# A change to a kernel

A Trainium2 kernel in Tile. Each change is traced through the code before it is run; then its result is given, and at the end why.

## The inputs

From the reference program:

~~~python
kernel_name = 'mk_prb_d2_jaxref_r8_37a456'
~~~

The reference program's inputs, by name, type and shape:

~~~text
L0_attn_x: float32 [32, 256, 128]
L0_attn_Wq: float32 [128, 128]
L0_attn_Wk: float32 [128, 128]
L0_attn_Wv: float32 [128, 128]
L0_attn_Wo: float32 [128, 128]
L0_ffn_gate_w: float32 [12, 128]
L0_ffn_expert_bias: float32 [12]
L0_ffn_w1: float32 [8, 256, 128]
L0_ffn_w2: float32 [8, 128, 256]
L1_attn_Wq: float32 [4, 128, 128]
L1_attn_Wk: float32 [4, 128, 128]
L1_attn_Wv: float32 [4, 128, 128]
L1_attn_Wg: float32 [4, 128, 128]
L1_attn_Wo: float32 [4, 128, 128]
L1_attn_W1: float32 [4, 128, 256]
L1_attn_W2: float32 [4, 256, 128]
L1_attn_ln_scale: float32 [128]
L1_attn_ln_bias: float32 [128]
L1_attn_gn_scale: float32 [4, 128]
L1_attn_gn_bias: float32 [4, 128]
L1_ffn_gate_w: float32 [8, 128]
L1_ffn_w_up: float32 [8, 384, 128]
L1_ffn_w_down: float32 [8, 128, 192]
L1_ffn_sg_gate: float32 [192, 128]
L1_ffn_sg_up: float32 [192, 128]
L1_ffn_sg_down: float32 [128, 192]
~~~

## The kernel

This version passes the check below.

~~~python
from contextlib import ExitStack
import numpy as np
import concourse.bass as bass
import concourse.bass_types as bass_types
import concourse.tile as tile
from concourse import mybir
from concourse._compat import with_exitstack
from concourse.masks import make_identity
F32 = mybir.dt.float32
U32 = mybir.dt.uint32
BF16 = mybir.dt.bfloat16
AF = mybir.ActivationFunctionType
ALU = mybir.AluOpType
AX = mybir.AxisListType
PSUM = bass.MemoryType.PSUM
P = 128
TB = 4
NTOK = TB * P
EPS = 1e-5
NEG = -1e30
H0, D0 = 16, 8
E0, EF0 = 12, 8
L1, H1, D1 = 4, 8, 16
E1, HALF = 8, 192
C_ACTIVE, C_EVERY = 4, 10
NCH = 14
NT0 = 40
@with_exitstack
def tile_two_layers(ctx: ExitStack, tc: tile.TileContext, t: dict, out: bass.AP):
    nc = tc.nc
    x = t["x"]
    NB = x.shape[0] // NTOK
    xv = x.rearrange("(b t p) d -> b p t d", t=TB, p=P)
    ov = out.rearrange("(b t p) d -> b p t d", t=TB, p=P)
    perm = ctx.enter_context(tc.tile_pool(name="perm", bufs=1))
    def const(pool, name, eng=None):
        src = t[name]
        dst = pool.tile(list(src.shape), F32, tag=name, name=name)
        (eng or nc.sync).dma_start(dst, src)
        return dst
    ident = perm.tile([P, P], F32, tag="ident", name="ident")
    make_identity(nc, ident)
    mhalf = perm.tile([P, TB * H1], F32, tag="mhalf", name="mhalf")
    nc.gpsimd.memset(mhalf, -0.5)
    NJ = NB * TB
    right = ctx.enter_context(ExitStack())
    xrpool = right.enter_context(tc.tile_pool(name="xrpool", bufs=1, side="right"))
    xres = [xrpool.tile([P, TB, P], F32, tag=f"xres{b}", name=f"xres{b}") for b in range(NB)]
    for b in range(2):
        nc.sync.dma_start(xres[b], xv[b])
    dram = ctx.enter_context(tc.tile_pool(name="dram", bufs=1, space=bass.MemoryType.DRAM))
    xkept = [dram.tile([P, TB, P], F32, tag=f"xkept{b}", name=f"xkept{b}") for b in range(NB)]
    xs = nc.dram_tensor("sorted_in", (NT0 * NTOK, P), F32, kind="Internal").ap()
    ys = nc.dram_tensor("sorted_out", (NT0 * NTOK, P), F32, kind="Internal").ap()
    xs_parts = bass_types.dram_disjoint_views(xs, 2 * NJ)
    rpool = right.enter_context(tc.tile_pool(name="rpool", bufs=1, side="right"))
    l0w = const(rpool, "l0w")
    gate0 = const(rpool, "gate0")
    ebias = const(rpool, "ebias")
    desc0 = const(rpool, "desc0")
    masks = const(perm, "masks")
    def rstd(small, ve, n):
        r = small.tile([P, n], F32, tag=f"rstd{n}", name="rstd")
        nc.gpsimd.tensor_tensor(r, ve, mhalf[:, :n], ALU.pow)
        return r
    def normalise(small, dst, src):
        st = small.tile([P, TB, 6], F32, tag="st", name="st")
        mv = small.tile([P, TB, 2], F32, tag="mv", name="mv")
        for i in range(TB):
            nc.vector.bn_stats(st[:, i, :], src[:, i, :])
        for i in range(TB):
            nc.vector.bn_aggr(mv[:, i, :], st[:, i, :])
        ve = small.tile([P, TB], F32, tag="ve", name="ve")
        nc.vector.tensor_scalar(ve, mv[:, :, 1], EPS, None, ALU.add)
        r = rstd(small, ve, TB)
        for i in range(TB):
            nc.vector.tensor_scalar(
                dst[:, i, :], src[:, i, :], mv[:, i, 0:1], r[:, i : i + 1], ALU.subtract, ALU.mult
            )
    def transposed(psum, src):
        ps = psum.tile([P, NTOK], F32, tag="mm", name="ps_t")
        for i in range(TB):
            nc.tensor.transpose(ps[:, i * P : (i + 1) * P], src[:, i, :], ident)
        return ps
    def top2(small, lg, desc, E, oh, w):
        shape = [P, TB, E]
        def big(name):
            return small.tile(shape, F32, tag=f"{name}{E}", name=name)
        def one(name):
            return small.tile([P, TB], F32, tag=f"{name}_1", name=name)
        def wide(a):
            return a.unsqueeze(2).to_broadcast(shape)
        def first_max(v, tag):
            m, k, p, oh_ = one(f"m{tag}"), big(f"k{tag}"), one(f"p{tag}"), oh[:, :, tag, :]
            nc.vector.tensor_reduce(m, v, AX.X, ALU.max)
            nc.vector.tensor_tensor(k, v, wide(m), ALU.is_equal)
            nc.vector.tensor_tensor(k, k, desc, ALU.mult)
            nc.vector.tensor_reduce(p, k, AX.X, ALU.max)
            nc.vector.tensor_tensor(oh_, desc, wide(p), ALU.is_equal)
            return m, oh_
        m1, oh1 = first_max(lg, 0)
        lg2 = big("lg2")
        nc.vector.scalar_tensor_tensor(lg2, oh1, NEG, lg, ALU.mult, ALU.add)
        m2, _ = first_max(lg2, 1)
        d, ex = one("d"), one("ex")
        nc.vector.tensor_tensor(d, m2, m1, ALU.subtract)
        nc.scalar.activation(ex, d, AF.Exp)
        nc.vector.tensor_scalar(d, ex, 1.0, None, ALU.add)
        nc.vector.reciprocal(w[:, :, 0], d)
        nc.vector.tensor_tensor(w[:, :, 1], ex, w[:, :, 0], ALU.mult)
    def slots(pool, psum, tag, oh, ntile):
        E = EF0
        m = pool.tile([P, NJ, E], F32, tag="m", name="m")
        nc.vector.tensor_tensor(m, oh[:, :, 0, :], oh[:, :, 1, :], ALU.add)
        m_ = m.rearrange("p j e -> p (j e)")
        before = psum.tile([P, NJ, E], F32, tag="mm", name="before")
        nc.tensor.matmul(before.rearrange("p j e -> p (j e)"), lhsT=sortc["below"], rhs=m_, start=True, stop=True)
        total = psum.tile([P, NJ, E], F32, tag="mm", name="total")
        nc.tensor.matmul(total.rearrange("p j e -> p (j e)"), lhsT=sortc["ones"], rhs=m_, start=True, stop=True)
        def running(a, n, bufs):
            k, i = 1, 0
            while k < n:
                b = bufs[i % 2]
                nc.vector.tensor_copy(b[:, :k], a[:, :k])
                nc.vector.tensor_tensor(b[:, k:], a[:, k:], a[:, : n - k], ALU.add)
                a, k, i = b, 2 * k, i + 1
            return a
        tot = pool.tile([P, NJ, E], F32, tag="tot", name="tot")
        nc.vector.tensor_copy(tot, total)
        two = [pool.tile([P, NJ, E], F32, tag=f"run{i}", name="run") for i in range(2)]
        inc = running(tot, NJ, two)
        over = pool.tile([P, E, 16], F32, tag="over", name="over")
        nc.vector.tensor_tensor(
            over, inc[:, NJ - 1, :].unsqueeze(2).to_broadcast([P, E, 16]), sortc["steps"], ALU.is_gt
        )
        need = pool.tile([P, E], F32, tag="need", name="need")
        nc.vector.tensor_reduce(need, over, AX.X, ALU.add)
        ends = running(need, E, [pool.tile([P, E], F32, tag=f"ends{i}", name="ends") for i in range(2)])
        first = pool.tile([P, E], F32, tag="first", name="first")
        nc.vector.tensor_tensor(first, ends, need, ALU.subtract)
        nc.vector.tensor_scalar(first, first, float(NTOK), None, ALU.mult)
        nc.vector.tensor_tensor(inc, inc, tot, ALU.subtract)
        nc.vector.tensor_tensor(inc, before, inc, ALU.add)
        nc.vector.tensor_tensor(inc, inc, first.unsqueeze(1).to_broadcast([P, NJ, E]), ALU.add)
        place = pool.tile([P, NJ, 2, E], F32, tag="place", name="place")
        nc.vector.tensor_tensor(place, oh, inc.unsqueeze(2).to_broadcast([P, NJ, 2, E]), ALU.mult)
        pos = pool.tile([P, NJ, 2], F32, tag="pos", name="pos")
        nc.vector.tensor_reduce(pos, place, AX.X, ALU.add)
        done = pool.tile([P, ntile, E], F32, tag="done", name="done")
        nc.vector.tensor_tensor(
            done, sortc["tiles"], ends.unsqueeze(1).to_broadcast([P, ntile, E]), ALU.is_ge
        )
        row = pool.tile([P, ntile], F32, tag="row", name="row")
        nc.vector.tensor_reduce(row, done, AX.X, ALU.add)
        nc.vector.tensor_scalar(row, row, float(E - 1), float(P), ALU.min, ALU.mult)
        nc.vector.tensor_tensor(row, row, sortc["part"].to_broadcast([P, ntile]), ALU.add)
        rows = perm.tile([P, ntile], U32, tag=f"{tag}_rows", name="rows")
        nc.vector.tensor_copy(rows, row)
        return pos, rows
    def whole(pool, tag, v):
        u = pool.tile(list(v.shape), U32, tag=tag, name=tag)
        nc.vector.tensor_copy(u, v)
        return u
    xpool = ctx.enter_context(tc.tile_pool(name="xpool", bufs=1))
    X = [xpool.tile([P, TB, P], F32, tag=f"X{b}", name=f"X{b}") for b in range(NB)]
    oh0 = rpool.tile([P, NJ, 2, EF0], F32, tag="oh0", name="oh0")
    w0 = rpool.tile([P, NJ, 2], F32, tag="w0", name="w0")
    sortc = {n: const(rpool, n, nc.scalar) for n in ("below", "ones", "steps", "tiles", "part")}
    with ExitStack() as ph:
        apool = ph.enter_context(tc.tile_pool(name="a_const", bufs=1))
        work = ph.enter_context(tc.tile_pool(name="a_work", bufs=2))
        small = ph.enter_context(tc.tile_pool(name="a_small", bufs=3))
        ps_s = ph.enter_context(tc.tile_pool(name="a_ps_s", bufs=3, space=PSUM))
        ps_m = ph.enter_context(tc.tile_pool(name="a_ps_m", bufs=2, space=PSUM))
        cbf = const(apool, "causal")
        kc = const(apool, "kc", nc.scalar)
        qb = const(apool, "qb")
        zero = apool.tile([P, TB * P], F32, tag="zero", name="zero")
        nc.vector.memset(zero, 0.0)
        identb = apool.tile([P, P], BF16, tag="identb", name="identb")
        nc.vector.tensor_copy(identb, ident)
        mask = apool.tile([P, 2, 4, P], BF16, tag="mask", name="mask")
        nc.vector.tensor_copy(mask, cbf.unsqueeze(2).to_broadcast([P, 2, 4, P]))
        vas, mws = [], []
        for i in range(2):
            va = apool.tile([P, TB, H0, 32], F32, tag=f"va{i}", name="va")
            nc.gpsimd.memset(va, 0.0)
            nc.gpsimd.memset(va[:, :, :, D0 : D0 + 1], 1.0)
            vas.append(va)
            mw = apool.tile([P, TB, 2, P], F32, tag=f"mw{i}", name="mw")
            nc.gpsimd.memset(mw, 0.0)
            mws.append(mw)
        def head(gp, c, gg, u):
            return gp * 8 + c * 4 + gg * 2 + u
        def rows(gp, gg):
            return slice(64 * gp + 32 * gg, 64 * gp + 32 * gg + 32)
        def turned(b):
            xnT = work.tile([P, NTOK], F32, tag="xnT", name="xnT", bufs=3)
            nc.scalar.copy(xnT, transposed(ps_m, X[b]))
            return xnT
        def prepare(b):
            if b + 2 < NB:
                nc.sync.dma_start(xres[b + 2], xv[b + 2])
            xn = X[b]
            normalise(small, xn, xres[b])
            yield
            xnT = turned(b)
            yield
            pl = ps_m.tile([P, TB, E0], F32, tag="mm", name="pl")
            for i in range(TB):
                nc.tensor.matmul(
                    pl[:, i, :], lhsT=xnT[:, i * P : (i + 1) * P], rhs=gate0, start=True, stop=True
                )
            lg = small.tile([P, TB, E0], F32, tag="lg", name="lg")
            nc.vector.tensor_tensor(lg, pl, ebias.unsqueeze(1).to_broadcast([P, TB, E0]), ALU.add)
            oh = small.tile([P, TB, 2, E0], F32, tag="oh", name="oh")
            w = small.tile([P, TB, 2], F32, tag="w", name="w")
            top2(small, lg, desc0, E0, oh, w)
            js = slice(b * TB, (b + 1) * TB)
            nc.vector.tensor_copy(oh0[:, js, :, :], oh[:, :, :, 0:EF0])
            nc.vector.tensor_reduce(w0[:, js, :], oh[:, :, :, 0:EF0], AX.X, ALU.add)
            nc.vector.tensor_tensor(w0[:, js, :], w0[:, js, :], w, ALU.mult)
            nc.vector.tensor_tensor(w, w, w0[:, js, :], ALU.subtract)
            wz = small.tile([P, TB], F32, tag="wz", name="wz")
            nc.vector.tensor_reduce(wz, w, AX.X, ALU.add)
            for i in range(TB):
                nc.vector.scalar_tensor_tensor(
                    xres[b][:, i, :], xn[:, i, :], wz[:, i : i + 1], xres[b][:, i, :], ALU.mult, ALU.add
                )
        def masked(ps, which):
            nc.tensor.matmul(
                ps, lhsT=identb, rhs=mask[:, which, : ps.shape[1], :], start=False, stop=True, skip_group_check=True
            )
        def front(b, st):
            xnT = turned(b)
            yield
            qa = work.tile([P, 2, NTOK], F32, tag="qa", name="qa")
            for c in range(2):
                pq = ps_m.tile([P, NTOK], F32, tag="mm", name="pq")
                nc.tensor.matmul(pq, lhsT=l0w[:, c, :], rhs=xnT, start=True, stop=True)
                nc.scalar.activation(qa[:, c, :], pq, AF.Identity, scale=D0 ** -0.5, bias=qb)
                yield
            ka = work.tile([P, 2, 2, NTOK], F32, tag="ka", name="ka")
            for c in range(2):
                pk = ps_m.tile([P, NTOK], F32, tag="mm", name="pk")
                nc.tensor.matmul(pk, lhsT=l0w[:, 2 + c, :], rhs=xnT, start=True, stop=True)
                for u in range(2):
                    nc.vector.scalar_tensor_tensor(
                        ka[:, c, u, :].rearrange("p (s k) -> p s k", s=2),
                        pk.rearrange("p (s k) -> p s k", s=2),
                        masks[:, 6 + u : 7 + u],
                        kc[:, c, u, :].unsqueeze(1).to_broadcast([P, 2, 2 * P]),
                        ALU.mult,
                        ALU.add,
                    )
                yield
            va, mw = vas[b % 2], mws[b % 2]
            pv = ps_m.tile([P, TB, P], F32, tag="mm", name="pv")
            for i in range(TB):
                nc.tensor.matmul(
                    pv[:, i, :], lhsT=xnT[:, i * P : (i + 1) * P], rhs=l0w[:, 4, :], start=True, stop=True
                )
            nc.scalar.copy(va[:, :, :, 0:D0], pv.rearrange("p t (h d) -> p t h d", d=D0))
            yield
            mv = mw.rearrange("p t c (g u r) -> p t g c u r", u=2, r=16)
            q2 = work.tile([P, 2, NTOK], F32, tag="q2", name="q2")
            st[b] = (q2, ka, va)
            def carry(s):
                pm = ps_m.tile([P, 2, 2, P], F32, tag="mm", name="pm")
                for c in range(2):
                    for i in range(2):
                        nc.tensor.transpose(pm[:, c, i, :], mw[:, 2 * s + i, c, :], ident)
                q_ = slice(2 * s * P, 2 * s * P + 2 * P)
                nc.vector.tensor_tensor(
                    q2[:, :, q_], pm.rearrange("p c i n -> p c (i n)"), qa[:, :, q_], ALU.add
                )
            for s in range(2):
                k0 = 2 * s * P
                ps = [ps_s.tile([P, 2, 4, P], F32, tag="s", name="ps0") for _ in range(2)]
                for c in range(2):
                    for gp in range(2):
                        for gg in range(2):
                            r = rows(gp, gg)
                            nc.tensor.matmul(
                                ps[gp][:, gg, 2 * c : 2 * c + 2, :],
                                lhsT=qa[r, c, k0 : k0 + P],
                                rhs=ka[r, c, :, k0 : k0 + P],
                                start=(c == 0),
                                stop=False,
                                skip_group_check=True,
                            )
                for gp in range(2):
                    for gg in range(2):
                        masked(ps[gp][:, gg, :, :], 0)
                    for c in range(2):
                        nc.vector.tensor_reduce(
                            mv[:, 2 * s, 2 * gp : 2 * gp + 2, c, :, 9],
                            ps[gp][:, :, 2 * c : 2 * c + 2, :],
                            AX.X,
                            ALU.max,
                            negate=True,
                        )
                yield
                for c in range(2):
                    ps = [ps_s.tile([P, 2, 2, 2 * P], F32, tag="s", name="ps1") for _ in range(2)]
                    for gp in range(2):
                        for gg in range(2):
                            r = rows(gp, gg)
                            nc.tensor.matmul(
                                ps[gp][:, gg, :, :],
                                lhsT=qa[r, c, k0 + P : k0 + 2 * P],
                                rhs=ka[r, c, :, k0 : k0 + 2 * P],
                                start=True,
                                stop=False,
                                skip_group_check=True,
                            )
                    for gp in range(2):
                        for gg in range(2):
                            masked(ps[gp][:, gg, :, P:], 0)
                        nc.vector.tensor_reduce(
                            mv[:, 2 * s + 1, 2 * gp : 2 * gp + 2, c, :, 9], ps[gp], AX.X, ALU.max, negate=True
                        )
                    yield
                    if s == 1 and c == 0:
                        carry(0)
                        yield
            carry(1)
            yield
        def back(b, st):
            q2, ka, va = st.pop(b)
            def scores(s, c=None):
                q0 = 2 * s * P
                ps = [ps_s.tile([P, 2, 4, P], F32, tag="s", name="pe") for _ in range(2)]
                for n in range(4):
                    for gp in range(2):
                        for gg in range(2):
                            r = rows(gp, gg)
                            if c is None:
                                nc.tensor.matmul(
                                    ps[gp][:, gg, n, :],
                                    lhsT=ka[r, n // 2, n % 2, q0 + P : q0 + 2 * P],
                                    rhs=q2[r, n // 2, q0 + P : q0 + 2 * P],
                                    start=(n == 0),
                                    stop=False,
                                    skip_group_check=True,
                                )
                            elif n < 2:
                                nc.tensor.matmul(
                                    ps[gp][:, gg, 2 * n : 2 * n + 2, :],
                                    lhsT=ka[r, c, n, q0 : q0 + P],
                                    rhs=q2[r, c, q0 : q0 + 2 * P],
                                    start=(n == 0),
                                    stop=False,
                                    skip_group_check=True,
                                )
                es = []
                for gp in range(2):
                    for gg in range(2):
                        masked(ps[gp][:, gg, :, :] if c is None else ps[gp][:, gg, 0::2, :], 1)
                    e = work.tile([P, 2, 4, P], F32, tag="e1" if c is None else "e0", name="e", bufs=4)
                    nc.scalar.activation(e, ps[gp], AF.Exp)
                    es.append(e)
                return es
            def weigh(s, c, e0, e1):
                po = ps_m.tile([P, 2, 2 * P], F32, tag="mm", name="po")
                for gp in range(2):
                    for kb in range(2):
                        for j in range(4):
                            gg, u = divmod(j, 2)
                            nc.tensor.matmul(
                                po[32 * j : 32 * j + 32, gp, kb * P :],
                                lhsT=va[:, 2 * s + kb, head(gp, c, gg, u), :],
                                rhs=e1[gp][:, gg, 2 * c + u, :]
                                if kb
                                else e0[gp][:, gg, 2 * u : 2 * u + 2, :].rearrange("p q n -> p (q n)"),
                                start=(kb == 0 and gp == 0),
                                stop=(kb == 1),
                                skip_group_check=True,
                                tile_position=(0, 32 * j),
                            )
                oT = work.tile([P, 2, 2 * P], F32, tag="ot", name="ot")
                nc.scalar.copy(oT, po)
                return oT
            def divided(c, oT, on):
                pt = ps_m.tile([P, 2, 2, P], F32, tag="mm", name="pt")
                for qt in range(2):
                    for gp in range(2):
                        nc.tensor.transpose(pt[:, qt, gp, :], oT[:, gp, qt * P : (qt + 1) * P], ident)
                pv = pt.rearrange("p q g (j r) -> p q (g j) r", r=32)
                rc = small.tile([P, 2, 8, 1], F32, tag="rc", name="rc")
                nc.vector.reciprocal(rc, pv[:, :, :, D0 : D0 + 1])
                nc.vector.tensor_tensor(
                    on[:, :, c * 64 : c * 64 + 64].rearrange("p q (h d) -> p q h d", d=D0),
                    pv[:, :, :, 0:D0],
                    rc.to_broadcast([P, 2, 8, D0]),
                    ALU.mult,
                )
            def turn(on):
                pt2 = ps_m.tile([P, 2, P], F32, tag="mm", name="pt2")
                for qt in range(2):
                    nc.tensor.transpose(pt2[:, qt, :], on[:, qt, :], ident)
                oo = work.tile([P, 2, P], F32, tag="oo", name="oo")
                nc.scalar.copy(oo, pt2)
                return oo
            def project(s, oo):
                py = ps_m.tile([P, 2, P], F32, tag="mm", name="py")
                for qt in range(2):
                    nc.tensor.matmul(py[:, qt, :], lhsT=oo[:, qt, :], rhs=l0w[:, 5, :], start=True, stop=True)
                dst = xres[b][:, 2 * s : 2 * s + 2, :]
                nc.vector.tensor_tensor(dst, py, dst, ALU.add)
            on = [work.tile([P, 2, P], F32, tag="on", name="on") for _ in range(2)]
            e1 = scores(0)
            yield
            e0 = scores(0, 0)
            yield
            oa = weigh(0, 0, e0, e1)
            yield
            e0 = scores(0, 1)
            yield
            divided(0, oa, on[0])
            yield
            f1 = scores(1)
            yield
            oa = weigh(0, 1, e0, e1)
            yield
            f0 = scores(1, 0)
            yield
            divided(1, oa, on[0])
            yield
            oa = weigh(1, 0, f0, f1)
            yield
            f0 = scores(1, 1)
            yield
            oo = turn(on[0])
            yield
            divided(0, oa, on[1])
            yield
            oa = weigh(1, 1, f0, f1)
            yield
            project(0, oo)
            yield
            divided(1, oa, on[1])
            yield
            yield
            oo = turn(on[1])
            yield
            yield
            project(1, oo)
            yield
        def ahead(b):
            for i in range(3 * b, min(NT0, 3 * b + 3)):
                nc.scalar.dma_start(xs[i * NTOK : (i + 1) * NTOK, :].rearrange("(p i) d -> p (i d)", p=P), zero)
            if b < NB // 2:
                for c in (2 * b + 2, 2 * b + 3):
                    if c < NB:
                        yield from prepare(c)
                        yield
            if b == NB // 2:
                pos, rows0 = slots(apool, ps_m, "s0", oh0, NT0)
                sorted_.append((whole(rpool, "from0", pos), rows0))
                yield
                far = small.tile([P, NJ, 2], F32, tag="far", name="far", bufs=1)
                nc.vector.tensor_reduce(far, oh0, AX.X, ALU.add)
                nc.vector.tensor_scalar(far, far, -float(2**20), float(2**20), ALU.mult, ALU.add)
                nc.vector.tensor_tensor(pos, pos, far, ALU.add)
                sorted_.append(whole(rpool, "to0", pos))
                yield
            if b >= NB // 2:
                n = 2 * NJ // (NB // 2)
                for i in range((b - NB // 2) * n, (b - NB // 2 + 1) * n):
                    j, k = divmod(i, 2)
                    nc.gpsimd.indirect_dma_start(
                        xs_parts[i],
                        bass.IndirectOffsetOnAxis(ap=sorted_[1][:, j, k : k + 1], axis=0),
                        X[j // TB][:, j % TB, :],
                        None,
                        bounds_check=NT0 * NTOK - 1,
                        oob_is_err=False,
                    )
                    yield
        st, sorted_ = {}, []
        for c in range(2):
            for _ in prepare(c):
                pass
        for _ in front(0, st):
            pass
        for b in range(NB):
            runs = [[back(b, st), 20, 0], [ahead(b), 16 if b >= NB // 2 else 8, 0]]
            if b + 1 < NB:
                runs.append([front(b + 1, st), 15, 0])
            while runs:
                r = min(runs, key=lambda r: r[2] / r[1])
                r[2] += 1
                if next(r[0], "end") == "end":
                    runs.remove(r)
    cwpool = ctx.enter_context(tc.tile_pool(name="cwpool", bufs=1))
    w1r = const(cwpool, "w1r")
    w2r = const(cwpool, "w2r")
    wr = const(cwpool, "wr")
    wvt = const(cwpool, "wvt")
    vecs = const(cwpool, "vecs")
    with ExitStack() as ph:
        dpool = ph.enter_context(tc.tile_pool(name="d_const", bufs=1))
        work = ph.enter_context(tc.tile_pool(name="b_work", bufs=3))
        small = ph.enter_context(tc.tile_pool(name="b_small", bufs=3))
        ps_h = ph.enter_context(tc.tile_pool(name="b_ps_h", bufs=2, space=PSUM))
        ps_y = ph.enter_context(tc.tile_pool(name="b_ps_y", bufs=2, space=PSUM))
        ps_m = ph.enter_context(tc.tile_pool(name="b_ps_m", bufs=2, space=PSUM))
        up = const(dpool, "up")
        down = const(dpool, "down")
        gate1 = const(dpool, "gate1")
        desc1 = const(dpool, "desc1")
        from0, rows0 = sorted_[0]
        for n in range(NT0):
            w12 = work.tile([P, 4 * P], F32, tag="w12", name="w12")
            nc.gpsimd.indirect_dma_start(
                w12, None, t["w12"], bass.IndirectOffsetOnAxis(ap=rows0[:, n : n + 1], axis=0)
            )
            xg = work.tile([P, TB, P], F32, tag="xg", name="xg")
            slot = slice(n * NTOK, (n + 1) * NTOK)
            nc.sync.dma_start(xg, xs[slot, :].rearrange("(p i) d -> p i d", p=P))
            xgT = work.tile([P, NTOK], F32, tag="xgT", name="xgT")
            nc.scalar.copy(xgT, transposed(ps_m, xg))
            ph_ = ps_h.tile([P, 2, NTOK], F32, tag="h", name="ph")
            for f in range(2):
                nc.tensor.matmul(ph_[:, f, :], lhsT=w12[:, f * P : (f + 1) * P], rhs=xgT, start=True, stop=True)
            hs = work.tile([P, 2, NTOK], F32, tag="hs", name="hs")
            nc.scalar.activation(hs, ph_, AF.Silu)
            py = ps_y.tile([P, TB, P], F32, tag="y", name="py")
            for i in range(TB):
                for f in range(2):
                    nc.tensor.matmul(
                        py[:, i, :],
                        lhsT=hs[:, f, i * P : (i + 1) * P],
                        rhs=w12[:, (2 + f) * P : (3 + f) * P],
                        start=(f == 0),
                        stop=(f == 1),
                    )
            yg = work.tile([P, TB, P], F32, tag="yg", name="yg")
            nc.vector.tensor_copy(yg, py)
            nc.sync.dma_start(ys[slot, :].rearrange("(p i) d -> p i d", p=P), yg)
        def route(b):
            for i in range(TB):
                j = b * TB + i
                yk = work.tile([P, 2, P], F32, tag="yk", name="yk", bufs=8)
                for k in range(2):
                    nc.gpsimd.indirect_dma_start(
                        yk[:, k, :], None, ys, bass.IndirectOffsetOnAxis(ap=from0[:, j, k : k + 1], axis=0)
                    )
                for k in range(2):
                    nc.vector.scalar_tensor_tensor(
                        xres[b][:, i, :], yk[:, k, :], w0[:, j, k : k + 1], xres[b][:, i, :], ALU.mult, ALU.add
                    )
            normalise(small, X[b], xres[b])
            xnT[b] = work.tile([P, NTOK], F32, tag="xnT", name="xnT", bufs=4)
            nc.scalar.copy(xnT[b], transposed(ps_m, X[b]))
            pl = ps_m.tile([P, TB, E1], F32, tag="mm", name="pl1")
            for i in range(TB):
                nc.tensor.matmul(
                    pl[:, i, :], lhsT=xnT[b][:, i * P : (i + 1) * P], rhs=gate1, start=True, stop=True
                )
            lg = small.tile([P, TB, E1], F32, tag="lg", name="lg1")
            nc.vector.tensor_copy(lg, pl)
            oh = small.tile([P, TB, 2, E1], F32, tag="oh", name="oh1")
            w = small.tile([P, TB, 2], F32, tag="w", name="w1_")
            top2(small, lg, desc1, E1, oh, w)
            nc.vector.tensor_tensor(oh, oh, w.unsqueeze(3).to_broadcast([P, TB, 2, E1]), ALU.mult)
            wb = dpool.tile([P, TB, E1], F32, tag=f"wt1_{b}", name=f"wt1_{b}")
            nc.vector.tensor_tensor(wb, oh[:, :, 0, :], oh[:, :, 1, :], ALU.add)
            wt1.append(wb)
        wt1, xnT = [], {}
        for b in range(2):
            route(b)
        def hidden(b, c):
            pg = ps_h.tile([P, 2, NTOK], F32, tag="h", name="pg")
            for f in range(2):
                nc.tensor.matmul(
                    pg[:, f, :], lhsT=up[:, f, c * P : (c + 1) * P], rhs=xnT[b], start=True, stop=True
                )
            sg = work.tile([P, NTOK], F32, tag="sg", name="sg")
            nc.scalar.activation(sg, pg[:, 0, :], AF.Silu)
            a = work.tile([P, NTOK], F32, tag="a", name="a", bufs=5)
            nc.vector.tensor_tensor(a, sg, pg[:, 1, :], ALU.mult)
            return a
        for b in range(NB):
            chunks = {}
            for e in range(E1 + 1):
                if e == 4 and b + 2 < NB:
                    route(b + 2)
                c0 = e * HALF // P
                for c in (c0, c0 + 1):
                    if c not in chunks:
                        chunks[c] = hidden(b, c)
                py = ps_y.tile([P, TB, P], F32, tag="y", name="py1")
                for i in range(TB):
                    for n in range(2):
                        nc.tensor.matmul(
                            py[:, i, :],
                            lhsT=chunks[c0 + n][:, i * P : (i + 1) * P],
                            rhs=down[:, 2 * e + n, :],
                            start=(n == 0),
                            stop=(n == 1),
                        )
                if e == E1:
                    nc.vector.tensor_tensor(xres[b], py, xres[b], ALU.add)
                    nc.sync.dma_start(xkept[b], xres[b])
                else:
                    for i in range(TB):
                        nc.vector.scalar_tensor_tensor(
                            xres[b][:, i, :], py[:, i, :], wt1[b][:, i, e : e + 1], xres[b][:, i, :], ALU.mult, ALU.add
                        )
    right.close()
    with ExitStack() as ph:
        cpool = ph.enter_context(tc.tile_pool(name="c_const", bufs=1))
        work = ph.enter_context(tc.tile_pool(name="c_work", bufs=2))
        small = ph.enter_context(tc.tile_pool(name="c_small", bufs=4))
        ps_s = ph.enter_context(tc.tile_pool(name="c_ps_s", bufs=2, space=PSUM))
        ps_y = ph.enter_context(tc.tile_pool(name="c_ps_y", bufs=1, space=PSUM))
        ps_m = ph.enter_context(tc.tile_pool(name="c_ps_m", bufs=3, space=PSUM))
        tq = const(cpool, "tq")
        tk = const(cpool, "tk", nc.scalar)
        hm = const(cpool, "hm", nc.scalar)
        causal = const(cpool, "causal01", nc.scalar)
        cm = const(cpool, "cm")
        ln_s, ln_b = vecs[:, 0:1], vecs[:, 1:2]
        wv = cpool.tile([P, L1, P], F32, tag="wv", name="wv")
        for l in range(L1):
            pw = ps_m.tile([P, P], F32, tag="mm", name="pw")
            nc.tensor.matmul(pw, lhsT=wvt[:, l, :], rhs=cm, start=True, stop=True)
            nc.scalar.copy(wv[:, l, :], pw)
        vas = []
        for i in range(C_ACTIVE):
            va = cpool.tile([P, TB, H1, 32], F32, tag=f"cva{i}", name="cva")
            nc.gpsimd.memset(va, 0.0)
            vas.append(va)
        def normed(b):
            st = small.tile([P, TB, 6], F32, tag="st", name="st")
            mv = small.tile([P, TB, 2], F32, tag="mv", name="mv")
            for i in range(TB):
                nc.vector.bn_stats(st[:, i, :], X[b][:, i, :])
            for i in range(TB):
                nc.vector.bn_aggr(mv[:, i, :], st[:, i, :])
            ve = small.tile([P, TB], F32, tag="ve", name="ve")
            nc.scalar.activation(ve, mv[:, :, 1], AF.Copy, bias=EPS)
            r = rstd(small, ve, TB)
            yield
            yield
            xh = work.tile([P, TB, P], F32, tag="xh", name="xh")
            for i in range(TB):
                nc.vector.tensor_scalar(
                    xh[:, i, :], X[b][:, i, :], mv[:, i, 0:1], r[:, i : i + 1], ALU.subtract, ALU.mult
                )
            yield
            xl = work.tile([P, NTOK], F32, tag="xl", name="xl", bufs=3)
            nc.scalar.activation(xl, transposed(ps_m, xh), AF.Identity, scale=ln_s, bias=ln_b)
            yield
            return xl
        def retention(l, b, va):
            xl = yield from normed(b)
            qh = work.tile([P, 2, NTOK], F32, tag="qh", name="qh", bufs=4)
            for c in range(2):
                pq = ps_m.tile([P, 2, 2 * P], F32, tag="mm", name="pq")
                nc.tensor.matmul(
                    pq.rearrange("p s n -> p (s n)"), lhsT=wr[:, l, c, :], rhs=xl, start=True, stop=True
                )
                nc.vector.tensor_tensor(
                    qh[:, c, :].rearrange("p (s n) -> p s n", s=2),
                    pq,
                    tq[:, c, :].unsqueeze(1).to_broadcast([P, 2, 2 * P]),
                    ALU.mult,
                )
                yield
            kt = work.tile([P, TB, H1, 2, D1], F32, tag="kt", name="kt", bufs=3)
            for s in range(2):
                pk = ps_m.tile([P, 2, 2 * P], F32, tag="mm", name="pk")
                for i in range(2):
                    tok = slice((2 * s + i) * P, (2 * s + i + 1) * P)
                    nc.tensor.matmul(
                        pk[:, i, :],
                        lhsT=xl[:, tok],
                        rhs=wr[:, l, 2:4, :].rearrange("p w n -> p (w n)"),
                        start=True,
                        stop=True,
                    )
                r = work.tile([P, 2, 2, P], F32, tag="rk", name="rk")
                nc.vector.tensor_tensor(r, pk.rearrange("p i (w n) -> p i w n", w=2), tk, ALU.mult)
                r = r.rearrange("p i w (h d) -> p i w h d", d=D1)
                kb = kt[:, 2 * s : 2 * s + 2, :, :, :]
                nc.gpsimd.tensor_tensor(kb[:, :, :, 0, :], r[:, :, 0, :, :], r[:, :, 1, :, :], ALU.add)
                nc.scalar.copy(kb[:, :, :, 1, :], kb[:, :, :, 0, :])
                yield
            pv = ps_m.tile([P, TB, P], F32, tag="mm", name="pv")
            for i in range(TB):
                nc.tensor.matmul(
                    pv[:, i, :], lhsT=xl[:, i * P : (i + 1) * P], rhs=wv[:, l, :], start=True, stop=True
                )
            nc.scalar.copy(va[:, :, :, 0:D1], pv.rearrange("p t (h d) -> p t h d", d=D1))
            yield
            gT = work.tile([P, NTOK], F32, tag="gT", name="gT", bufs=4)
            pg = ps_m.tile([P, NTOK], F32, tag="mm", name="pg")
            nc.tensor.matmul(pg, lhsT=wr[:, l, 4, :], rhs=xl, start=True, stop=True)
            nc.scalar.activation(gT, pg, AF.Silu)
            yield
            kh = work.tile([P, 2, NTOK], F32, tag="kh", name="kh", bufs=3)
            for c in range(2):
                ph_ = ps_m.tile([P, TB, P], F32, tag="mm", name="pkh")
                for i in range(TB):
                    nc.tensor.transpose(ph_[:, i, :], kt[:, i, 4 * c : 4 * c + 4, :, :].rearrange("p h w d -> p (h w d)"), ident)
                nc.scalar.copy(kh[:, c, :], ph_.rearrange("p t n -> p (t n)"))
                yield
            pst = ps_m.tile([P, 2, 2, P], F32, tag="mm", name="pst")
            for s in range(2):
                for c in range(2):
                    nc.tensor.matmul(
                        pst[:, s, c, :],
                        lhsT=kt[:, 2 * s, 4 * c : 4 * c + 4, :, :].rearrange("p h w d -> p (h w d)"),
                        rhs=va[:, 2 * s, 4 * c : 4 * c + 4, :].rearrange("p h d -> p (h d)"),
                        start=True,
                        stop=True,
                    )
            st = work.tile([P, 4, P], F32, tag="state", name="state", bufs=3)
            nc.vector.tensor_tensor(
                st, pst.rearrange("p s c n -> p (s c) n"), hm.unsqueeze(1).to_broadcast([P, 4, P]), ALU.mult
            )
            yield
            yt = work.tile([P, TB, P], F32, tag="yt", name="yt")
            for c in range(2):
                pss = [ps_s.tile([P, 2, TB, P], F32, tag="s", name="ps") for _ in range(2)]
                for i in range(TB):
                    tok = slice(i * P, (i + 1) * P)
                    for g in range(4):
                        rows = slice(32 * g, 32 * g + 32)
                        nc.tensor.matmul(
                            pss[g // 2][:, g % 2, i, :],
                            lhsT=kh[rows, c, tok],
                            rhs=qh[rows, c, tok],
                            start=True,
                            stop=True,
                        )
                att = [work.tile([P, 2, TB, P], F32, tag="att", name="att", bufs=4) for _ in range(2)]
                nc.vector.tensor_tensor(
                    att[0].rearrange("p g t n -> p (g t) n"),
                    pss[0].rearrange("p g t n -> p (g t) n"),
                    causal.unsqueeze(1).to_broadcast([P, 2 * TB, P]),
                    ALU.mult,
                )
                nc.scalar.copy(att[1], pss[1])
                nc.gpsimd.affine_select(
                    out=att[1].rearrange("p g t n -> p (g t) n"),
                    in_=att[1].rearrange("p g t n -> p (g t) n"),
                    pattern=[[0, 2 * TB], [1, P]],
                    compare_op=ALU.is_ge,
                    fill=0.0,
                    base=0,
                    channel_multiplier=-1,
                )
                yield
                yield
                py = ps_y.tile([P, TB, P], F32, tag="y", name="py")
                for s in range(2):
                    nc.tensor.matmul(
                        py[:, 2 * s + 1, :],
                        lhsT=st[:, 2 * s + c, :],
                        rhs=qh[:, c, (2 * s + 1) * P : (2 * s + 2) * P],
                        start=(s == 0),
                        stop=False,
                        skip_group_check=True,
                    )
                for i in range(TB):
                    for g in range(4):
                        nc.tensor.matmul(
                            py[32 * g : 32 * g + 32, i, :],
                            lhsT=va[:, i, 4 * c + g, :],
                            rhs=att[g // 2][:, g % 2, i, :],
                            start=False,
                            stop=True,
                            skip_group_check=True,
                            tile_position=(0, 32 * g),
                        )
                yT = work.tile([P, TB, P], F32, tag="yT", name="yT")
                nc.scalar.copy(yT, py)
                yield
                pt = ps_m.tile([P, TB, 4, 32], F32, tag="mm", name="pyt")
                for i in range(TB):
                    nc.tensor.transpose(pt[:, i, :, :].rearrange("p h d -> p (h d)"), yT[:, i, :], ident)
                nc.scalar.copy(
                    yt[:, :, c * 64 : c * 64 + 64].rearrange("p t (h d) -> p t h d", d=D1), pt[:, :, :, 0:D1]
                )
                yield
            NG = TB * H1
            yv = yt.rearrange("p t (h d) -> p (t h) d", d=D1)
            sq = work.tile([P, NG, D1], F32, tag="sq", name="sq")
            nc.scalar.activation(sq, yv, AF.Square)
            va_ = small.tile([P, NG], F32, tag="va", name="va")
            nc.vector.tensor_reduce(va_, sq, AX.X, ALU.add)
            nc.scalar.activation(va_, va_, AF.Copy, scale=1.0 / D1, bias=EPS)
            r = rstd(small, va_, NG)
            yield
            yield
            yn = work.tile([P, TB, P], F32, tag="yn", name="yn")
            nc.gpsimd.tensor_tensor(
                yn.rearrange("p t (h d) -> p (t h) d", d=D1), yv, r.unsqueeze(2).to_broadcast([P, NG, D1]), ALU.mult
            )
            yield
            yield
            z = work.tile([P, NTOK], F32, tag="z", name="z")
            nc.scalar.activation(
                z, transposed(ps_m, yn), AF.Identity, scale=vecs[:, 2 + l : 3 + l], bias=vecs[:, 2 + L1 + l : 3 + L1 + l]
            )
            zg = work.tile([P, NTOK], F32, tag="zg", name="zg")
            nc.gpsimd.tensor_tensor(zg, z, gT, ALU.mult)
            yield
            yield
            po = ps_m.tile([P, TB, P], F32, tag="mm", name="po")
            for i in range(TB):
                nc.tensor.matmul(
                    po[:, i, :], lhsT=zg[:, i * P : (i + 1) * P], rhs=wr[:, l, 5, :], start=True, stop=True
                )
            nc.vector.tensor_tensor(X[b], po, X[b], ALU.add)
            yield
        def feed_forward(l, b):
            xl = yield from normed(b)
            ph_ = ps_s.tile([P, 2, NTOK], F32, tag="s", name="ph")
            for f in range(2):
                nc.tensor.matmul(
                    ph_[:, f, :], lhsT=w1r[:, l, f * P : (f + 1) * P], rhs=xl, start=True, stop=True
                )
            hs = work.tile([P, 2, NTOK], F32, tag="hs", name="hs")
            nc.scalar.activation(hs, ph_, AF.Gelu_apprx_tanh)
            yield
            yield
            py = ps_m.tile([P, TB, P], F32, tag="mm", name="pf")
            for i in range(TB):
                for f in range(2):
                    nc.tensor.matmul(
                        py[:, i, :],
                        lhsT=hs[:, f, i * P : (i + 1) * P],
                        rhs=w2r[:, l, f, :],
                        start=(f == 0),
                        stop=(f == 1),
                    )
            nc.vector.tensor_tensor(X[b], py, X[b], ALU.add)
            yield
        def chain(b):
            for l in range(L1):
                yield from retention(l, b, vas[b % C_ACTIVE])
                yield from feed_forward(l, b)
            o = work.tile([P, TB, P], F32, tag="o", name="o")
            nc.sync.dma_start(o, xkept[b])
            nc.gpsimd.tensor_tensor(o, X[b], o, ALU.add)
            nc.sync.dma_start(ov[b], o)
        todo, active, n = list(range(NB)), [], 0
        while todo or active:
            if todo and len(active) < C_ACTIVE and n >= (NB - len(todo)) * C_EVERY:
                active.append(chain(todo.pop(0)))
            active = [r for r in active if next(r, "end") != "end"]
            n += 1
def _place(h):
    gp, c, gg, u = h // 8, h // 4 % 2, h // 2 % 2, h % 2
    return c, 64 * gp + 32 * gg + 16 * u
def _padded(w):
    out = np.zeros((P, 2, P), w.dtype)
    for h in range(H0):
        c, r = _place(h)
        out[:, c, r : r + D0] = w[:, h * D0 : (h + 1) * D0]
    return out
def _constants():
    f = np.float32
    p, S = np.arange(P), 2 * P
    after = np.where(p[None, :] > p[:, None], NEG, 0.0).astype(f)
    masks = np.stack(
        [(p // D0) % 4 == j for j in range(4)]
        + [(p // D1) % 2 == j for j in range(2)]
        + [(p // 16) % 2 == j for j in range(2)],
        1,
    ).astype(f)
    kc = np.zeros((P, 2, 2, S), f)
    qb = np.zeros((P, 1), f)
    for h in range(H0):
        c, r = _place(h)
        kc[r + D0, c, (r // 16) % 2] = (np.arange(S) - P).astype(f) * f(2.0) ** f(-8.0 * (h + 1) / H0)
        kc[r + D0 + 1, c, (r // 16) % 2] = 1.0
        qb[r + D0] = 1.0
    n = np.arange(S)
    inv = (1.0 / np.power(f(10000.0), np.arange(0, D1, 2, dtype=f) / f(D1))).astype(f)
    ang = (n.astype(f)[:, None] * inv[None, :]).astype(f)[:, np.arange(D1) // 2]
    cos, sin = np.cos(ang), np.where(np.arange(D1) % 2 == 0, -1.0, 1.0) * np.sin(ang)
    gamma = (1.0 - np.exp(np.linspace(np.log(1 / 32), np.log(1 / 64), H1))).astype(f)
    decay = np.exp(n[:, None] * np.log(gamma).astype(np.float64)[None, :])
    tq = np.stack([cos, sin], 1)[:, None] * decay[:, :, None, None]
    tq = tq.reshape(S, 2, P).transpose(2, 1, 0)
    tk = np.stack([cos, -sin], 1)[:, :, None] / decay[:, None, :, None]
    tk = tk.reshape(2, P, 2, P).transpose(1, 0, 2, 3)
    hm = (p[:, None] // 32) == (p[None, :] // 32)
    cm = (p[:, None] == p[None, :]) - ((p[:, None] // D1) == (p[None, :] // D1)) / D1
    return {
        "causal": np.stack([after, after.T], 1),
        "kc": kc,
        "qb": qb,
        "masks": masks,
        "tq": tq.astype(f),
        "tk": tk.astype(f),
        "hm": hm.astype(f),
        "cm": cm.astype(f),
        "below": (p[:, None] < p[None, :]).astype(f),
        "ones": np.ones((P, P), f),
        "steps": np.broadcast_to(np.arange(16, dtype=f) * NTOK, (P, EF0, 16)),
        "tiles": np.broadcast_to(np.arange(NT0, dtype=f)[:, None], (P, NT0, EF0)),
        "part": p[:, None].astype(f),
        "causal01": (p[None, :] >= p[:, None]).astype(f),
        "desc0": np.broadcast_to(np.arange(E0, 0, -1, dtype=f), (P, TB, E0)),
        "desc1": np.broadcast_to(np.arange(E1, 0, -1, dtype=f), (P, TB, E1)),
    }
def kernel(**inputs):
    import concourse.bacc as _bacc
    from concourse.bass_utils import run_bass_kernel_spmd as _run
    a = {k: np.asarray(v) for k, v in inputs.items()}
    x = a["L0_attn_x"]
    n = x.shape[0] * x.shape[1]
    def per_channel(w):
        return w.transpose(2, 0, 1)
    swap = np.arange(P) ^ 1
    wq, wk = a["L1_attn_Wq"], a["L1_attn_Wk"]
    wq2 = np.stack([wq.reshape(L1, P, H1, D1), wq[:, :, swap].reshape(L1, P, H1, D1)], 3).reshape(L1, P, 2 * P)
    wu, wd = a["L1_ffn_w_up"], a["L1_ffn_w_down"]
    up = np.stack(
        [
            np.concatenate([wu[:, :HALF].reshape(-1, P), a["L1_ffn_sg_gate"]]),
            np.concatenate([wu[:, HALF:].reshape(-1, P), a["L1_ffn_sg_up"]]),
        ]
    )
    up = np.concatenate([up, np.zeros((2, NCH * P - up.shape[1], P), up.dtype)], 1)
    down = np.zeros((E1 + 1, 2 * P, P), wd.dtype)
    for e in range(E1 + 1):
        lo = e % 2 * P // 2
        down[e, lo : lo + HALF] = (wd[e] if e < E1 else a["L1_ffn_sg_down"]).T
    wo = a["L0_attn_Wo"].T.reshape(2, 2, 4 * D0, P).transpose(1, 0, 2, 3).reshape(P, P)
    arrays = {
        "x": x.reshape(n, P),
        "l0w": np.concatenate(
            [_padded(a["L0_attn_Wq"].T), _padded(a["L0_attn_Wk"].T), a["L0_attn_Wv"].T[:, None], wo[:, None]], 1
        ),
        "gate0": a["L0_ffn_gate_w"].T,
        "ebias": np.broadcast_to(a["L0_ffn_expert_bias"], (P, E0)),
        "w12": np.concatenate(
            [a["L0_ffn_w1"].transpose(0, 2, 1), a["L0_ffn_w2"].reshape(EF0, P, 2, P).transpose(0, 3, 2, 1).reshape(EF0, P, 2 * P)],
            2,
        ).reshape(EF0 * P, 4 * P),
        "wr": np.stack(
            [wq2[:, :, :P], wq2[:, :, P:], wk, wk[:, :, swap], a["L1_attn_Wg"], a["L1_attn_Wo"]], 1
        ).transpose(2, 0, 1, 3),
        "wvt": a["L1_attn_Wv"].transpose(2, 0, 1),
        "w1r": a["L1_attn_W1"].transpose(1, 0, 2),
        "w2r": a["L1_attn_W2"].reshape(L1, 2, P, P).transpose(2, 0, 1, 3),
        "vecs": np.concatenate(
            [a["L1_attn_ln_scale"][None], a["L1_attn_ln_bias"][None], a["L1_attn_gn_scale"], a["L1_attn_gn_bias"]]
        ).T,
        "gate1": a["L1_ffn_gate_w"].T,
        "up": per_channel(up),
        "down": down.reshape(2 * E1 + 2, P, P).transpose(1, 0, 2),
        **_constants(),
    }
    arrays = {f"in_{k}": np.ascontiguousarray(v) for k, v in arrays.items()}
    nc = _bacc.Bacc("TRN2", target_bir_lowering=False, num_devices=1)
    t = {
        k[3:]: nc.dram_tensor(k, v.shape, mybir.dt.from_np(v.dtype), kind="ExternalInput").ap()
        for k, v in arrays.items()
    }
    out = nc.dram_tensor("out_0", (n, P), F32, kind="ExternalOutput").ap()
    with tile.TileContext(nc) as tc:
        tile_two_layers(tc, t, out)
    r = _run(nc, [arrays], core_ids=[0])
    return r.results[0]["out_0"].reshape(x.shape)
~~~

## The check

Each version is built for the chip and then run in the instruction-level simulator with its race detector on. The run must end, and the outputs must be finite and agree with the reference within bounds. A version can fail by a data race, a semaphore race, a deadlock, NaN or inf, wrong values, a read of memory that it has not written, or a refusal by the build. The simulator fills memory that was never written with NaN and refuses most reads of bytes that still belong to an earlier tile. Tile gives a tile its slot at its first write; tiles of one tag take their slots in the order in which the code first writes them, while other ready work may be reordered; a deadlock over slots is found when the kernel is built.

## Change 1, to the kernel above

~~~diff
--- before.py
+++ after.py
@@ -341,7 +341,7 @@
                                     lhsT=ka[r, n // 2, n % 2, q0 + P : q0 + 2 * P],
                                     rhs=q2[r, n // 2, q0 + P : q0 + 2 * P],
                                     start=(n == 0),
-                                    stop=False,
+                                    stop=True,
                                     skip_group_check=True,
                                 )
                             elif n < 2:
@@ -350,15 +350,19 @@
                                     lhsT=ka[r, c, n, q0 : q0 + P],
                                     rhs=q2[r, c, q0 : q0 + 2 * P],
                                     start=(n == 0),
-                                    stop=False,
+                                    stop=True,
                                     skip_group_check=True,
                                 )
                 es = []
                 for gp in range(2):
-                    for gg in range(2):
-                        masked(ps[gp][:, gg, :, :] if c is None else ps[gp][:, gg, 0::2, :], 1)
                     e = work.tile([P, 2, 4, P], F32, tag="e1" if c is None else "e0", name="e", bufs=4)
                     nc.scalar.activation(e, ps[gp], AF.Exp)
+                    ed = e if c is None else e[:, :, 0::2, :]
+                    nd = 4 if c is None else 2
+                    nc.gpsimd.affine_select(
+                        out=ed, in_=ed, pattern=[[0, 2], [0, nd], [1, P]], compare_op=ALU.is_ge,
+                        fill=0.0, base=0, channel_multiplier=-1,
+                    )
                     es.append(e)
                 return es
             def weigh(s, c, e0, e1):
~~~

### Trace

1. The diff, in order.
 - Hunk 1a: the `c is None` score matmuls in `back` get `stop=True`. They write PSUM tag "s", `[P,2,4,P]`, 2 banks per tile.
 - Hunk 1b: the `n < 2` matmuls get the same `stop=True`.
 - Hunk 2a: the `masked(..., 1)` matmuls after the scores are removed.
 - Hunk 2b: `Exp` now reads unmasked `ps[gp]`. `nc.gpsimd.affine_select` then works in place on `e` (tag "e1") or on `e[:, :, 0::2, :]` (tag "e0"). No tile, pool or semaphore is added.

2. The flags. For gp=0, gg=0, n=0 the start matmul clears one bank, since `ps[gp][:, gg]` is 4·128·4 = 2048 bytes. n=1,2,3 have start=False on other columns, find their bits clear and overwrite. In the `c` form, n=0 writes slots 0:2 and n=1 writes slots 2:4. All four slots are therefore written. The Trainium skill's PSUM page says `last_mm` has no observable effect, so an earlier stop changes no sum. The row groups (gp, gg) use four different banks, which leaves no row-tile collision.

3. Operand legality. GpSimd reads and writes `e`, which is in SBUF, never `ps`. The pattern is `[[0,2],[0,nd],[1,P]]`: for `c is None`, nd=4 matches `[P,2,4,P]`; otherwise nd=2 matches `[P,2,2,P]`. Three free dims and float32 raise no size conflict. Space does not grow.

4. Is the kept half the right one? `_constants` gives `after[p,n]=NEG` for n>p, and `which=1` takes `after.T`, which is NEG for p>n. With an identity lhsT the removed matmul added NEG where key p exceeds query n. The select computes n − p and keeps values ≥ 0. At p=0, n=0 it keeps; at p=127, n=0 it fills 0; at p=127, n=127 it keeps. The triangles agree. In `e0`, slots 0 and 2 are query tile 0 for u=0 and u=1, while slots 1 and 3 are query tile 1 against earlier keys and need no mask. `0::2` picks the right ones.

5. Is the order of accesses kept? Exp writes `e`, the select reads and writes it, then `weigh` reads `e1[gp]` and `e0[gp]` on TensorE. Each goes through the tile, so Tile draws ACT → Pool → PE edges. A Pool core touches only its own partitions here, and consecutive selects use different `e` tiles. Slot rotation of 4 is unchanged: two `e` per call, and reuse waits for the reader in `weigh`. Neither a race nor a slot cycle follows.

6. What does Exp now receive at masked positions? Previously they held about −1e30, giving 0. Now they hold s(key) − max, where `front` took the max with `masked(ps[gp][:, gg, :, :], 0)`, over allowed keys only. Future keys are outside that max, so their exponent is not bounded by 0.

7. Numbers for head 0. `kc[r + D0]` is `(key − 128) · 2^(−8·1/16)`, slope 0.7071, and `qb` puts 1.0 in that row. Query 0 of a segment has only key 0 allowed, so its max is s(0). For key 127 the exponent is 127·0.7071 + q·(k127 − k0) = 89.80 + q·(k127 − k0). Key 126 gives 89.09 plus its own dot difference. Float32 exp exceeds its largest finite value above about 88.72. Key 64 gives 45.3, finite. Head 1 has slope 0.5946 and reaches 75.5, normally finite. In the second key tile, query 128 and key 255 differ by the same 127 positions, though the max there covers 129 keys.

8. Could the dot difference save it? It would have to be below −1.08 for key 127 at query 0 of every segment, and below −0.37 for key 126. The difference changes sign with the data, and there are two segments per batch `b`. Some segment, very probably the first, yields +inf in `e`. The Trainium skill's ScalarE page describes out-of-range handling but gives exp no finite cap below this.

9. Does the inf reach `weigh`? The select replaces p>n by fill 0.0, and every overflowing entry lies there. If this is a true select, inf·0 is not formed, and the sum at column D0 and the output stay finite. The inf nevertheless stands in `e` as the output of `nc.scalar.activation(e, ps[gp], AF.Exp)`, before the select runs. No line clamps the argument.

10. Weighing. Flags, triangle, strides, ordering and slots close. What remains is the Exp over future keys: ALiBi growth to 89.80 passes the float32 limit, so an inf is produced on the way on every schedule. The printed lines do not show whether intermediates are checked for finiteness. If only the outputs count, the values would agree. The forecast is a non-finite value at the first `scores` Exp calls.

Verdict before the run: it produces NaN or inf (chance of passing: 30 in 100).

### Result

The version produced NaN or inf.

~~~text
NonfiniteError: dt.float32@pe_453_set:[[1024, 128], [1, 1024]]_acted has 10 nonfinite elements, 0.00762939453125%
~~~

## Trying a fix

Steps 6, 7 and 9 found it: `pe_453` is a `name="pe"` tile, `_acted` is likely its Exp output, and 10 of its 128 × 1024 elements are nonfinite. The repair must bound the argument before Exp; GpSimd, which cannot read PSUM, leaves that to VectorE.

~~~diff
--- before.py
+++ after.py
@@ -357,5 +357,6 @@
                 for gp in range(2):
                     e = work.tile([P, 2, 4, P], F32, tag="e1" if c is None else "e0", name="e", bufs=4)
-                    nc.scalar.activation(e, ps[gp], AF.Exp)
+                    nc.vector.tensor_scalar(e, ps[gp], 80.0, None, ALU.min)
+                    nc.scalar.activation(e, e, AF.Exp)
                     ed = e if c is None else e[:, :, 0::2, :]
                     nd = 4 if c is None else 2
~~~

Allowed scores have their maximum subtracted, so they stay near or below 0 and a cap of 80 leaves them unchanged. Future keys give at most about 5.5e34, which is finite, and the select then writes 0. No tile is added; the new VectorE write takes the slot of `e` and Tile orders it before Exp. The remaining risk is a fault in the strided select, which the stopped run may have hidden. Chance of passing: 88 in 100.

The patched version passed the check.

The run confirms that no nonfinite value remains and that the outputs agree; the patched version was not run on a chip. The patch cures the fault: Exp never receives more than 80, while allowed scores pass unchanged. The mask matmuls stay out and the select stays. What it gives up is an extra VectorE pass over each `ps[gp]`, and Exp now waits for it.

## Why change 1 failed

The deciding point is that the check tests intermediate results for finiteness, here that of Exp, and not only the outputs. The message shows this: it stops at Exp, before the select could act. Before the change, the `masked(..., 1)` matmuls put the future keys' arguments near -1e30, so Exp gave 0. Chip harm is unclear: a true select would discard the inf before `weigh`, but how it treats inf was not tried on a chip.

The trace in hindsight. The forecast of the change was right; steps 6, 7 and 9 decided it.

Step 7 is false in "Head 1 has slope 0.5946 and reaches 75.5": `f(2.0) ** f(-8.0 * (h + 1) / H0)` at h=1 gives 0.5, so 63.5. Its "89.09" for key 126 rounds to 89.10. Neither changes the finding.

The failed run settles what steps 8 and 10 left open: the data's dot difference did not prevent the overflow, and an intermediate is checked. The patched version's pass, with the select kept after Exp, shows that its triangle and strides give agreeing outputs, as step 4 found.

To carry over. When a mask moves from before an exponential to after it, compute the largest unmasked argument, bias included, against a max taken over allowed entries only, and compare it with about 88.72 for float32; a later select does not undo an inf that the checker has already seen.
